# A change to a kernel

A Trainium2 kernel in Tile for eight cores. Each change is traced through the code before it is run; then its result is given, and at the end why.

## The inputs

From the reference program:

~~~python
kernel_name = 'mk_adj_resnorm_d2_adj_r2_6a0649'
~~~

The reference program's inputs, by name, type and shape, before any split over the cores:

~~~text
x: bfloat16 [2048, 256]
adj: bfloat16 [2048, 2048]
L1_gnn_W_sa: bfloat16 [256, 256]
L1_gnn_a_sa: bfloat16 [1, 512]
L1_gnn_W_gcnb: bfloat16 [256, 256]
L1_gnn_b_gcnb: bfloat16 [256]
L1_gnn_Wa: bfloat16 [1, 512]
L1_gnn_ba: bfloat16 [1]
L1_gnn_Wb: bfloat16 [1, 512]
L1_gnn_bb: bfloat16 [1]
~~~

## The kernel

This version passes the check below.

~~~python
from concourse import bass, mybir
from concourse.libnrt import PhysicalAddress, get_dma_mask_from_physical, logical_to_physical_core_id
F32 = mybir.dt.float32
BF16 = mybir.dt.bfloat16
ALU = mybir.AluOpType
ACT = mybir.ActivationFunctionType
ENG = mybir.EngineType
PSUM = bass.MemoryType.PSUM
GROUPS = [list(range(8))]
D = 256
PIECES = ((0, 0, 64), (0, 64, 128), (1, 0, 64), (1, 64, 128))
def input_shard_spec():
    return {"adj": (("core_a", "core_b", "hbm"), None)}
def kernel(tc, ins, outs):
    nc = tc.nc
    x, adj = ins["x"], ins["adj"]
    W_sa, a_sa = ins["L1_gnn_W_sa"], ins["L1_gnn_a_sa"]
    W_g, b_g = ins["L1_gnn_W_gcnb"], ins["L1_gnn_b_gcnb"]
    Wa, ba, Wb, bb = ins["L1_gnn_Wa"], ins["L1_gnn_ba"], ins["L1_gnn_Wb"], ins["L1_gnn_bb"]
    out = outs[0]
    V, S, G, T = nc.vector, nc.scalar, nc.gpsimd, nc.tensor
    AX = mybir.AxisListType.X
    with tc.tile_pool(name="c", bufs=1) as cp, tc.tile_pool(name="w", bufs=2) as wp, tc.tile_pool(
        name="ps", bufs=1, space=PSUM
    ) as pp, tc.manual_schedule(engines={ENG.PE, ENG.DVE, ENG.Activation, ENG.SP, ENG.Pool}):
        a0c = [cp.tile([128, 512], BF16, name=f"a0c{c}") for c in range(4)]
        a1h = [cp.tile([128, 1024], BF16, name=f"a1h{c}") for c in range(2)]
        a_nat = [[a[:] for a in a0c], [a1h[c // 2][:, (c % 2) * 512 : (c % 2 + 1) * 512] for c in range(4)]]
        m_nat = [[cp.tile([128, 512], BF16, name=f"m_nat{t}{c}") for c in range(4)] for t in range(2)]
        x_sb = [cp.tile([128, 4, 257], BF16, name=f"x_sb{c}") for c in range(4)]
        x_loc = cp.tile([128, 2, D], BF16, name="x_loc")
        wsa = cp.tile([128, 2, D], BF16, name="wsa")
        wsaT = cp.tile([128, 2, D], BF16, name="wsaT")
        wg = cp.tile([128, 2, 258], BF16, name="wg")
        wr2 = cp.tile([128, 2, 2], BF16, name="wr2")
        bg_row = cp.tile([1, 258], BF16, name="bg_row")
        a_row = cp.tile([1, 512], BF16, name="a_row")
        a_rep = cp.tile([128, 4, 128], BF16, name="a_rep")
        ones_m = cp.tile([128, 128], BF16, name="ones_m")
        ident = cp.tile([128, 128], BF16, name="ident")
        eps = cp.tile([128, 2], F32, name="eps")
        NH = cp.tile([128, 1], F32, name="NH")
        warm = cp.tile([128, 512], BF16, name="warm")
        dummy = cp.tile([128, 1], F32, name="dummy")
        at = cp.tile([128, 16, 256], BF16, name="at")
        nt = cp.tile([128, 16, 256], BF16, name="nt")
        edge = cp.tile([128, 16, 256], BF16, name="edge")
        eraw = cp.tile([128, 16, 256], BF16, name="eraw")
        sl_sb = cp.tile([128, 256], F32, name="sl_sb")
        et = cp.tile([128, 16, 256], BF16, name="et")
        x1p = [cp.tile([128, 258], BF16, name=f"x1p{t}") for t in range(2)]
        x1a = [cp.tile([128, 8, 130], BF16, name=f"x1a{t}") for t in range(2)]
        x1b = [cp.tile([128, 8, 128], BF16, name=f"x1b{t}") for t in range(2)]
        x1t = cp.tile([128, 2, 256], BF16, name="x1t")
        sr = [x1a[t][:, :, 0:2].bitcast(F32) for t in range(2)]
        msr = [cp.tile([128, 8, 1], F32, name=f"msr{t}") for t in range(2)]
        th = cp.tile([128, 2, 2], F32, name="th")
        sg = cp.tile([128, 2, 2], F32, name="sg")
        sgb = cp.tile([128, 2], F32, name="sgb")
        isg = cp.tile([128, 2], F32, name="isg")
        den = cp.tile([128, 2], F32, name="den")
        ca = cp.tile([128, 2], F32, name="ca")
        wl_rep = cp.tile([128, 2, 128], BF16, name="wl_rep")
        pe = cp.tile([128, 2], F32, name="pe")
        uA = cp.tile([128, 2, 256], BF16, name="uA")
        dj = cp.tile([128, 2], F32, name="dj")
        hp = [cp.tile([128, 258], BF16, name=f"hp{t}") for t in range(2)]
        hg = [cp.tile([128, 8, 258], BF16, name=f"hg{t}") for t in range(2)]
        o_loc = [cp.tile([128, D], BF16, name=f"o_loc{t}") for t in range(2)]
        og = [cp.tile([128, 8, D], BF16, name=f"og{t}") for t in range(2)]
        V.memset(warm[:], 0.0)
        for c in range(4):
            V.memset(x_sb[c][:, :, 256:257], 1.0)
        V.memset(eps[:], 1e-5)
        V.memset(NH[:], -0.5)
        for t in range(2):
            V.memset(hp[t][:, 256:258], 1.0)
        V.memset(og[1][:], 0.0)
        xv = x.rearrange("(c q p) d -> c p q d", p=128, q=4)
        def load_a0(eng, c):
            eng.dma_start(a_nat[0][c], adj[0:128, c * 512 : (c + 1) * 512])
        def load_a1(eng, c):
            eng.dma_start(a1h[c][:], adj[128:256, c * 1024 : (c + 1) * 1024])
        def load_x(eng, c):
            eng.dma_start(x_sb[c][:, :, 0:256], xv[c])
        load_a0(nc.sync, 0)
        load_a0(S, 2)
        load_a0(nc.sync, 1)
        load_a0(S, 3)
        S.preload_act_table_set("natural_log_exp_and_others")
        load_a1(nc.sync, 0)
        load_a1(nc.sync, 1)
        load_x(nc.sync, 0)
        load_x(nc.sync, 1)
        nc.sync.dma_start(wsa[:], W_sa.rearrange("(k p) d -> p k d", p=128))
        load_x(nc.sync, 2)
        load_x(nc.sync, 3)
        pid = nc.sync.partition_id()
        nc.sync.dma_start(x_loc[:], x[bass.ds(pid * 256, 256), :].rearrange("(t p) d -> p t d", t=2))
        G.dma_start(a_row[:], a_sa[:, :])
        G.memset(ident[:], 1.0)
        G.affine_select(
            out=ident[:], in_=ident[:], pattern=[[1, 128]], compare_op=ALU.is_equal, fill=0.0, base=0,
            channel_multiplier=-1,
        )
        G.memset(ones_m[:], 1.0)
        G.memset(og[0][:], 0.0)
        coll = tc.collective(
            replica_groups=GROUPS,
            shared_outs=[x1a[0][:], x1b[0][:], x1a[1][:], x1b[1][:], hg[0][:], hg[1][:], og[0][:], og[1][:]], sems=10,
        )
        cc = coll.__enter__()
        nc.sync.dma_start(wg[:, :, 0:256], W_g.rearrange("(k p) d -> p k d", p=128))
        with nc.allow_non_contiguous_dma(reason="tiny"):
            for n, W in ((0, Wa), (1, Wb)):
                wv = W.rearrange("o (h k p) -> (o p) h k", p=128, k=2)
                nc.sync.dma_start(wg[:, :, 256 + n], wv[:, 0, :])
                nc.sync.dma_start(wr2[:, :, n], wv[:, 1, :])
            nc.sync.dma_start(bg_row[:, 0:256], b_g.rearrange("(o n) -> o n", o=1))
            nc.sync.dma_start(bg_row[:, 256:257], ba.rearrange("(o n) -> o n", o=1))
            nc.sync.dma_start(bg_row[:, 257:258], bb.rearrange("(o n) -> o n", o=1))
        def bank(name, n, dt=F32):
            return pp.tile([128, 512], dt, name=name, tag=f"b{n}")
        def warmup(n, w):
            for _ in range(n):
                T.matmul(w, warm[:, 0:128], warm[:, 0 : w.shape[-1]], start=True, stop=True, skip_group_check=True)
        trs, trs_at = {}, {}
        def a_tr(t, g, n, eng=S):
            tr = bank(f"tr{t}{g}", n)
            trs[t, g] = tr
            for q in range(4):
                T.matmul(
                    tr[:, q * 128 : (q + 1) * 128], a_nat[t][g][:, q * 128 : (q + 1) * 128], ident[:],
                    start=(q == 0), stop=(q == 3), skip_group_check=True,
                )
            js, sl = slice(4 * g, 4 * g + 4), slice(t * 128, (t + 1) * 128)
            trs_at[t, g] = lambda e: (e.copy if e is S else e.tensor_copy)(
                at[:, js, sl], tr[:].rearrange("p (q i) -> p q i", q=4)
            )
            if eng is not None:
                trs_at[t, g](eng)
        def m_tr(t, g, eng):
            tr = trs[t, g]
            for q in range(4):
                T.matmul(
                    tr[:, q * 128 : (q + 1) * 128], m_nat[t][g][:, q * 128 : (q + 1) * 128], dg[t][:],
                    start=False, stop=(q == 3), skip_group_check=True,
                )
            js, sl = slice(4 * g, 4 * g + 4), slice(t * 128, (t + 1) * 128)
            src = tr[:].rearrange("p (q i) -> p q i", q=4)
            if eng is S:
                S.copy(nt[:, js, sl], src)
            else:
                V.tensor_copy(nt[:, js, sl], src)
        def mm1(t, g):
            for q in range(4):
                j = 4 * g + q
                T.matmul(
                    acc[t][:, 0:257], nt[:, j, t * 128 : (t + 1) * 128], x_sb[g][:, q, :],
                    start=(j == 0), stop=(j == 15),
                )
        srl = [x1p[t][:, 0:2].bitcast(F32) for t in range(2)]
        cn = [cp.tile([128, 4], F32, name=f"cn{t}") for t in range(2)]
        dg = [cp.tile([128, 128], BF16, name=f"dg{t}") for t in range(2)]
        rr = [cp.tile([128, 1], F32, name=f"rr{t}") for t in range(2)]
        def count(t, c):
            V.tensor_scalar(
                out=m_nat[t][c][:], in0=a_nat[t][c], scalar1=0.0, scalar2=0.0, op0=ALU.is_gt, op1=ALU.add,
                accum_out=cn[t][:, c : c + 1],
            )
        def ratio(t):
            cj = wp.tile([128, 4], F32, name="cj")
            cm = wp.tile([128, 1], F32, name="cm")
            V.tensor_scalar(
                out=cj[:], in0=cn[t][:], scalar1=2.5e-25, scalar2=0.0, op0=ALU.max, op1=ALU.add, accum_out=cm[:]
            )
            G.tensor_tensor(out=rr[t][:], in0=cm[:], in1=NH[:], op=ALU.pow)
        def diag(t):
            V.tensor_scalar(out=dg[t][:], in0=ident[:], scalar1=rr[t][:], scalar2=None, op0=ALU.mult)
        def big(t, g, eng=V):
            js, sl = slice(4 * g, 4 * g + 4), slice(t * 128, (t + 1) * 128)
            if eng is V:
                eng.tensor_scalar(
                    out=edge[:, js, sl], in0=at[:, js, sl], scalar1=0.0, scalar2=None, op0=ALU.not_equal
                )
            else:
                eng.tensor_scalar(
                    out=edge[:, js, sl], in0=at[:, js, sl], scalar1=0.0, scalar2=0.0, op0=ALU.is_equal,
                    op1=ALU.is_equal,
                )
        def ln1(t, fill=()):
            w = wp.tile([128, D], F32, name="w")
            deg = acc[t][:, 256:257]
            V.scalar_tensor_tensor(
                out=w[:], in0=x_loc[:, t, :], scalar=deg, in1=acc[t][:, 0:256], op0=ALU.mult, op1=ALU.add
            )
            e2 = wp.tile([128, 1], F32, name="e2")
            V.tensor_scalar(out=e2[:], in0=deg, scalar1=deg, scalar2=1e-5, op0=ALU.mult, op1=ALU.mult)
            st = wp.tile([128, 6], F32, name="st")
            mv = wp.tile([128, 2], F32, name="mv")
            V.bn_stats(out=st[:], in_=w[:])
            V.bn_aggr(out=mv[:], in_=st[:])
            for f in fill:
                f()
            lv = wp.tile([128, 1], F32, name="lv")
            rs = wp.tile([128, 1], F32, name="rs")
            S.activation(lv[:], mv[:, 1:2], ACT.Ln, bias=e2[:])
            S.activation(rs[:], lv[:], ACT.Exp, scale=-0.5)
            dot = wp.tile([128, 1], F32, name="dot")
            junk = wp.tile([128, D], F32, name="junk")
            V.scalar_tensor_tensor(
                out=junk[:], in0=w[:], scalar=mv[:, 0:1], in1=mi[:, 0:256], op0=ALU.subtract, op1=ALU.mult,
                accum_out=dot[:],
            )
            V.tensor_scalar(
                out=x1p[t][:, 2:258], in0=w[:], scalar1=mv[:, 0:1], scalar2=rs[:], op0=ALU.subtract, op1=ALU.mult
            )
            V.tensor_scalar(out=srl[t], in0=dot[:], scalar1=rs[:], scalar2=None, op0=ALU.mult)
        incs = {}
        def send(s, dst, src):
            incs[s] = incs.get(s, 0) + cc.remote_dma_broadcast_einops(
                dst, src, remote_sem=cc.sems[s], repeat="R p f -> S p R f"
            )
        def left_a(t):
            sl = slice(t * 128, (t + 1) * 128)
            tx = bank("tx", 5 if t == 0 else 4, BF16)
            for k in range(2):
                T.transpose(tx[:, k * 128 : (k + 1) * 128], x1p[t][:, 2 + k * 128 : 130 + k * 128], ident[:])
            (S.copy if t == 0 else V.tensor_copy)(x1t[:, :, sl], tx[:, 0:256].rearrange("p (k i) -> p k i", k=2))
        def left_b(t):
            for k in range(2):
                T.matmul(
                    sl_ps[:, t * 128 : (t + 1) * 128], wl_rep[:, k, :], x1t[:, k, t * 128 : (t + 1) * 128],
                    start=(k == 0), stop=(k == 1), skip_group_check=True,
                )
        def left_c(t):
            S.copy(sl_sb[:, t * 128 : (t + 1) * 128], sl_ps[:, t * 128 : (t + 1) * 128])
        wps = bank("wps", 0)
        warmup(4, wps[:])
        warmup(1, wps[:, 0:128])
        arp = bank("arp", 0)
        for g in (0, 2, 1, 3):
            a_tr(0, g, 1 + g)
            count(0, g)
        ratio(0)
        for b in range(4):
            T.matmul(
                arp[:, b * 128 : (b + 1) * 128], a_row[0:1, b * 128 : (b + 1) * 128], ones_m[0:1, :],
                start=(b == 0), stop=(b == 3), skip_group_check=True,
            )
        S.copy(a_rep[:], arp[:].rearrange("p (q i) -> p q i", q=4))
        count(1, 0)
        diag(0)
        big(0, 0, G)
        a_tr(1, 0, 6, eng=None)
        a_tr(1, 1, 5, eng=None)
        count(1, 1)
        count(1, 2)
        a_tr(1, 2, 7, eng=None)
        m_tr(0, 0, S)
        m_tr(0, 1, V)
        m_tr(0, 2, S)
        m_tr(0, 3, S)
        count(1, 3)
        ratio(1)
        big(0, 1, G)
        acc = [bank("acc0", 0), None]
        mm1(0, 0)
        a_tr(1, 3, 1, eng=None)
        wtp = bank("wtp", 2, BF16)
        for b in range(2):
            for k in range(2):
                T.transpose(
                    wtp[:, (2 * b + k) * 128 : (2 * b + k + 1) * 128], wsa[:, k, b * 128 : (b + 1) * 128], ident[:]
                )
        trs_at[1, 0](V)
        diag(1)
        trs_at[1, 1](V)
        S.copy(wsaT[:], wtp[:].rearrange("p (b d) -> p b d", b=2))
        trs_at[1, 2](S)
        trs_at[1, 3](S)
        big(1, 0, G)
        mm1(0, 1)
        mm1(0, 2)
        big(0, 2)
        m_tr(1, 0, V)
        mm1(0, 3)
        mi = bank("mi", 3)
        for b in range(2):
            T.matmul(mi[:, 0:256], a_rep[:, 2 + b, :], wsaT[:, b, :], start=(b == 0), stop=(b == 1))
        m_tr(1, 1, S)
        m_tr(1, 2, S)
        ln1(0, [lambda: m_tr(1, 3, V)])
        big(0, 3)
        acc[1] = bank("acc1", 6)
        mm1(1, 0)
        mm1(1, 1)
        mm1(1, 2)
        mm1(1, 3)
        send(0, x1a[0][:].bitcast(F32), x1p[0][:, 0:130].bitcast(F32))
        send(1, x1b[0][:], x1p[0][:, 130:258])
        def decay(t):
            S.activation(dj[:, t : t + 1], srl[t], ACT.Exp, scale=-0.01)
            S.activation(hp[t][:, 256:257], srl[t], ACT.Exp, scale=-0.01)
        phs = [None, None]
        def project(t):
            ph = phs[t] = bank("ph", 2)
            for k in range(2):
                T.matmul(
                    ph[:, 0:256], x1t[:, k, t * 128 : (t + 1) * 128], wsa[:, k, :], start=(k == 0), stop=(k == 1)
                )
        def share(t):
            S.activation(hp[t][:, 0:256], phs[t][:, 0:256], ACT.Copy, scale=dj[:, t : t + 1])
        left_a(0)
        wlp = bank("wlp", 4)
        for k in range(2):
            for b in range(2):
                T.matmul(
                    wlp[:, k * 128 : (k + 1) * 128], wsaT[:, b, k * 128 : (k + 1) * 128], a_rep[:, b, :],
                    start=(b == 0), stop=(b == 1),
                )
        S.copy(wl_rep[:], wlp[:, 0:256].rearrange("p (k d) -> p k d", k=2))
        decay(0)
        fbs = [bank("fb0", 1), bank("fb1", 7)]
        for t in range(2):
            T.matmul(fbs[t][:, 0:258], ones_m[0:1, :], bg_row[:], start=True, stop=False, skip_group_check=True)
        project(0)
        sl_ps = bank("sl_ps", 5)
        left_b(0)
        UA = bank("UA", 0)
        def xs(t, r, k):
            return x1a[t][:, r, 2:130] if k == 0 else x1b[t][:, r, :]
        def mma(t, k):
            for r in range(8):
                T.matmul(
                    UA[:, k * 256 : (k + 1) * 256], xs(t, r, k), at[:, 2 * r + t, :],
                    start=(t == 0 and r == 0 and k == 0), stop=(t == 1 and r == 7), skip_group_check=True,
                )
        opened = set()
        def mme(t, h, rs, stop=False):
            for r in rs:
                T.matmul(
                    UE[h][:, 0:257], et[:, 2 * r + t, h * 128 : (h + 1) * 128], hg[t][:, r, 0:257],
                    start=h not in opened, stop=stop and r == rs[-1], skip_group_check=True,
                )
                opened.add(h)
        def escale(t):
            G.tensor_scalar(out=msr[t][:], in0=sr[t], scalar1=-0.99, scalar2=None, op0=ALU.mult)
        def eexp(t, r, lo=0, hi=256):
            j = 2 * r + t
            S.activation(eraw[:, j, lo:hi], sl_sb[:, lo:hi], ACT.Exp, bias=msr[t][:, r, :], scale=-0.99)
        def emin(t, r, n=1, lo=0, hi=256):
            js = slice(2 * r + t, 2 * (r + n - 1) + t + 1, 2)
            V.tensor_tensor(out=et[:, js, lo:hi], in0=eraw[:, js, lo:hi], in1=edge[:, js, lo:hi], op=ALU.min)
        scs = {}
        def esum(t, r):
            sc = scs[t, r] = wp.tile([128, 2, 256], F32, name="sc2", bufs=3)
            for q in range(2):
                V.tensor_scalar(
                    out=sc[:, q, :], in0=sl_sb[:], scalar1=sr[t][:, r + q, :], scalar2=0.0, op0=ALU.add, op1=ALU.max
                )
        def esum_pool(t, r, n, lo, hi):
            sc = scs[t, r] = wp.tile([128, n, hi - lo], F32, name="sc4", bufs=1)
            G.tensor_tensor(
                out=sc[:], in0=sl_sb[:, lo:hi].rearrange("p (o i) -> p o i", o=1).to_broadcast([128, n, hi - lo]),
                in1=sr[t][:, r : r + n, :].to_broadcast([128, n, hi - lo]), op=ALU.add,
            )
        def eexp2(t, r, n=2, lo=0, hi=256):
            js = slice(2 * r + t, 2 * (r + n - 1) + t + 1, 2)
            S.activation(eraw[:, js, lo:hi], scs[t, r][:], ACT.Exp, scale=-0.99)
        def emul(t, r):
            js = slice(2 * r + t, 2 * r + t + 3, 2)
            G.tensor_tensor(out=et[:, js, :], in0=eraw[:, js, :], in1=edge[:, js, :], op=ALU.mult)
        for i, ap in ((0, x1a[0]), (1, x1b[0])):
            cc.wait_inc(cc.sems[i], incs[i], acquire=[ap[:]])
        def mma_k(t, k, rs):
            for r in rs:
                T.matmul(
                    UA[:, k * 256 : (k + 1) * 256], xs(t, r, k), at[:, 2 * r + t, :],
                    start=(t == 0 and r == 0 and k == 0), stop=(t == 1 and r == 7), skip_group_check=True,
                )
        mma_k(0, 0, range(0, 8))
        escale(0)
        ln1(1)
        left_c(0)
        share(0)
        for r in range(4):
            eexp(0, r, 0, 128)
        send(3, x1a[1][:].bitcast(F32), x1p[1][:, 0:130].bitcast(F32))
        send(4, x1b[1][:], x1p[1][:, 130:258])
        send(2, hg[0][:], hp[0][:])
        left_a(1)
        mma_k(0, 1, range(0, 3))
        big(1, 1)
        big(1, 2)
        big(1, 3)
        left_b(1)
        left_c(1)
        decay(1)
        project(1)
        for i, ap in ((3, x1a[1]), (4, x1b[1]), (2, hg[0])):
            cc.wait_inc(cc.sems[i], incs[i], acquire=[ap[:]])
        mma_k(0, 1, range(3, 8))
        slc = bank("slc", 3)
        for t in range(2):
            for k in range(2):
                T.matmul(
                    slc[:, t : t + 1], x1t[:, k, t * 128 : (t + 1) * 128], wl_rep[:, k, 0:1],
                    start=(t == 0 and k == 0), stop=(k == 1), skip_group_check=True,
                )
        for t in range(2):
            for k in range(2):
                T.matmul(
                    fbs[t][:, 256:258], x1t[:, k, t * 128 : (t + 1) * 128], wr2[:, k, :], start=False, stop=False,
                    skip_group_check=True,
                )
        mma(1, 0)
        mma(1, 1)
        UE = [bank("UE0", 6), bank("UE1", 4)]
        emin(0, 0, 4, 0, 128)
        esum_pool(0, 0, 4, 128, 256)
        share(1)
        send(5, hg[1][:], hp[1][:])
        cc.wait_inc(cc.sems[5], incs[5], acquire=[hg[1][:]])
        escale(1)
        esum(0, 4)
        eexp2(0, 4)
        emul(0, 4)
        esum(0, 6)
        eexp2(0, 0, 4, 128, 256)
        eexp2(0, 6)
        emul(0, 6)
        esum(1, 4)
        emin(0, 0, 4, 128, 256)
        esum(1, 6)
        eexp(1, 0)
        eexp(1, 1)
        eexp2(1, 4)
        emul(1, 4)
        S.activation(pe[:], slc[:, 0:2], ACT.Exp, scale=0.01)
        V.tensor_copy(uA[:], UA[:].rearrange("p (k i) -> p k i", k=2))
        emin(1, 0, 2)
        eexp(1, 2)
        eexp(1, 3)
        eexp2(1, 6)
        emin(1, 2, 2)
        emin(1, 6, 2)
        mme(0, 0, (0, 1, 2, 3, 4, 5, 6, 7))
        mme(0, 1, (0, 1, 2, 3))
        for t in range(2):
            sl = slice(t * 128, (t + 1) * 128)
            for k in range(2):
                T.matmul(
                    fbs[t][:, 0:258], uA[:, k, sl], wg[:, k, :], start=False, stop=(k == 1), skip_group_check=True
                )
        mme(1, 0, (0, 1, 4, 5, 2, 3, 6, 7), stop=True)
        mme(0, 1, (4, 5, 6, 7))
        mme(1, 1, (0, 1, 4, 5, 2, 3, 6, 7), stop=True)
        for t in range(2):
            S.activation(th[:, t, :], fbs[t][:, 256:258], ACT.Exp, scale=-1.0)
        S.activation(dummy[:], eps[:, 0:1], ACT.Tanh)
        V.tensor_scalar(out=pe[:], in0=pe[:], scalar1=1e-5, scalar2=None, op0=ALU.mult)
        V.tensor_scalar(out=sg[:], in0=th[:], scalar1=1e15, scalar2=1.0, op0=ALU.min, op1=ALU.add)
        V.reciprocal(sgb[:], sg[:, :, 1])
        V.tensor_scalar(out=isg[:], in0=sg[:, :, 0], scalar1=2.0, scalar2=None, op0=ALU.mult)
        t1s = [wp.tile([128, D], F32, name=f"t1{t}") for t in range(2)]
        def other(t):
            if t == 0:
                V.tensor_scalar(
                    out=t1s[t][:], in0=fbs[t][:, 0:256], scalar1=sgb[:, t : t + 1], scalar2=0.5, op0=ALU.mult,
                    op1=ALU.mult,
                )
            else:
                V.tensor_scalar(
                    out=t1s[t][:], in0=fbs[t][:, 0:256], scalar1=sgb[:, t : t + 1], scalar2=0.5, op0=ALU.mult,
                    op1=ALU.mult,
                )
        other(0)
        y2s, mvs, rss = [None, None], [None, None], [None, None]
        def weight(t):
            V.scalar_tensor_tensor(
                out=den[:, t : t + 1], in0=UE[t][:, 256:257], scalar=pe[:, t : t + 1], in1=isg[:, t : t + 1],
                op0=ALU.add, op1=ALU.mult,
            )
            V.reciprocal(ca[:, t : t + 1], den[:, t : t + 1])
        def mix(t):
            t2 = wp.tile([128, D], F32, name="t2")
            V.scalar_tensor_tensor(
                out=t2[:], in0=t1s[t][:], scalar=den[:, t : t + 1], in1=UE[t][:, 0:256], op0=ALU.mult, op1=ALU.add
            )
            y2s[t] = t2
        def gate(t):
            t3 = wp.tile([128, D], F32, name="t3")
            S.activation(t3[:], y2s[t][:], ACT.Tanh, scale=ca[:, t : t + 1])
            y2s[t] = t3
        def residual(t):
            y2 = wp.tile([128, D], F32, name="y2")
            V.scalar_tensor_tensor(
                out=y2[:], in0=y2s[t][:], scalar=0.5, in1=x1p[t][:, 2:258], op0=ALU.mult, op1=ALU.add
            )
            y2s[t] = y2
        def moments(t):
            st = wp.tile([128, 6], F32, name="st2")
            mvs[t] = wp.tile([128, 2], F32, name="mv2")
            V.bn_stats(out=st[:], in_=y2s[t][:])
            if t == 0:
                weight(1)
            V.bn_aggr(out=mvs[t][:], in_=st[:])
            rss[t] = wp.tile([128, 1], F32, name="rs2")
            if t == 0:
                v = wp.tile([128, 1], F32, name="v2")
                V.tensor_scalar(out=v[:], in0=mvs[t][:, 1:2], scalar1=1e-5, scalar2=None, op0=ALU.add)
                G.tensor_tensor(out=rss[t][:], in0=v[:], in1=NH[:], op=ALU.pow)
            else:
                sd = wp.tile([128, 1], F32, name="sd2")
                S.activation(sd[:], mvs[t][:, 1:2], ACT.Sqrt, bias=eps[:, 0:1])
                def late():
                    V.reciprocal(rss[t][:], sd[:])
                return late
        def finish(t):
            V.tensor_scalar(
                out=o_loc[t][:], in0=y2s[t][:], scalar1=mvs[t][:, 0:1], scalar2=rss[t][:], op0=ALU.subtract,
                op1=ALU.mult,
            )
        weight(0)
        mix(0)
        gate(0)
        other(1)
        residual(0)
        moments(0)
        mix(1)
        gate(1)
        S.activation(dummy[:], eps[:, 0:1], ACT.Sqrt)
        finish(0)
        residual(1)
        moments(1)()
        finish(1)
        for arm in tc.SwitchCoreId([ENG.Pool]):
            me = arm.logical % 8
            dst = logical_to_physical_core_id(arm.logical - me, arm.node_id_4, trn_type="TRN2")
            pa = PhysicalAddress.from_phys(dst, node_id=arm.node_id_4)
            mask = get_dma_mask_from_physical(arm.pa.phys % 128, dst)
            for i, (t, lo, hi) in enumerate(PIECES):
                cc.remote_dma(
                    og[t][lo:hi, me, :], o_loc[t][lo:hi, :], remote_sem=cc.sems[6 + i], pid=pa.pnc,
                    routing_id=pa.rid, dma_engine_mask=mask,
                )
            if me == 0:
                total = 0
                for r in range(8):
                    src = logical_to_physical_core_id(arm.logical - me + r, arm.node_id_4, trn_type="TRN2")
                    total += bin(get_dma_mask_from_physical(src, dst)).count("1")
                for i, (t, lo, hi) in enumerate(PIECES):
                    cc.wait_inc(cc.sems[6 + i], total, acquire=[og[t][lo:hi]])
        coll.__exit__(None, None, None)
        ov = out.rearrange("(r t p) d -> t p r d", p=128, t=2)
        for t, lo, hi in PIECES:
            nc.sync.dma_start(ov[t][lo:hi], og[t][lo:hi])
~~~

## The check

Each version is built for the chip and then run in the instruction-level simulator with its race detector on. The run must end, and the outputs must be finite and agree with the reference within bounds. A version can fail by a data race, a semaphore race, a deadlock, NaN or inf, wrong values, a read of memory that it has not written, or a refusal by the build. The simulator fills memory that was never written with NaN and refuses most reads of bytes that still belong to an earlier tile. Tile gives a tile its slot at its first write; tiles of one tag take their slots in the order in which the code first writes them, while other ready work may be reordered; a deadlock over slots is found when the kernel is built.

## Change 1, to the kernel above

~~~diff
--- before.py
+++ after.py
@@ -440,12 +440,10 @@
         S.activation(pe[:], slc[:, 0:2], ACT.Exp, scale=0.01)
         V.tensor_copy(uA[:], UA[:].rearrange("p (k i) -> p k i", k=2))
         emin(1, 0, 2)
+        V.tensor_scalar(out=pe[:], in0=pe[:], scalar1=1e-5, scalar2=None, op0=ALU.mult)
         eexp(1, 2)
         eexp(1, 3)
-        eexp2(1, 6)
-        emin(1, 2, 2)
-        emin(1, 6, 2)
-        mme(0, 0, (0, 1, 2, 3, 4, 5, 6, 7))
+        mme(0, 0, (0, 1, 2, 3, 4, 5))
         mme(0, 1, (0, 1, 2, 3))
         for t in range(2):
             sl = slice(t * 128, (t + 1) * 128)
@@ -453,29 +451,30 @@
                 T.matmul(
                     fbs[t][:, 0:258], uA[:, k, sl], wg[:, k, :], start=False, stop=(k == 1), skip_group_check=True
                 )
-        mme(1, 0, (0, 1, 4, 5, 2, 3, 6, 7), stop=True)
-        mme(0, 1, (4, 5, 6, 7))
-        mme(1, 1, (0, 1, 4, 5, 2, 3, 6, 7), stop=True)
+        mme(0, 0, (6, 7))
+        mme(1, 0, (0, 1))
+        mme(0, 1, (4, 5))
+        mme(1, 0, (2, 3))
+        mme(0, 1, (6, 7))
+        mme(1, 0, (4, 5, 6, 7), stop=True)
+        mme(1, 1, (0, 1, 2, 3, 4, 5, 6, 7), stop=True)
         for t in range(2):
             S.activation(th[:, t, :], fbs[t][:, 256:258], ACT.Exp, scale=-1.0)
+        eexp2(1, 6)
         S.activation(dummy[:], eps[:, 0:1], ACT.Tanh)
-        V.tensor_scalar(out=pe[:], in0=pe[:], scalar1=1e-5, scalar2=None, op0=ALU.mult)
+        t1s = [wp.tile([128, D], F32, name=f"t1{t}") for t in range(2)]
+        def other(t):
+            V.tensor_scalar(
+                out=t1s[t][:], in0=fbs[t][:, 0:256], scalar1=sgb[:, t : t + 1], scalar2=0.5, op0=ALU.mult,
+                op1=ALU.mult,
+            )
         V.tensor_scalar(out=sg[:], in0=th[:], scalar1=1e15, scalar2=1.0, op0=ALU.min, op1=ALU.add)
+        emin(1, 2, 2)
         V.reciprocal(sgb[:], sg[:, :, 1])
         V.tensor_scalar(out=isg[:], in0=sg[:, :, 0], scalar1=2.0, scalar2=None, op0=ALU.mult)
-        t1s = [wp.tile([128, D], F32, name=f"t1{t}") for t in range(2)]
-        def other(t):
-            if t == 0:
-                V.tensor_scalar(
-                    out=t1s[t][:], in0=fbs[t][:, 0:256], scalar1=sgb[:, t : t + 1], scalar2=0.5, op0=ALU.mult,
-                    op1=ALU.mult,
-                )
-            else:
-                V.tensor_scalar(
-                    out=t1s[t][:], in0=fbs[t][:, 0:256], scalar1=sgb[:, t : t + 1], scalar2=0.5, op0=ALU.mult,
-                    op1=ALU.mult,
-                )
         other(0)
+        emin(1, 6, 2)
+        other(1)
         y2s, mvs, rss = [None, None], [None, None], [None, None]
         def weight(t):
             V.scalar_tensor_tensor(
@@ -502,10 +501,14 @@
         def moments(t):
             st = wp.tile([128, 6], F32, name="st2")
             mvs[t] = wp.tile([128, 2], F32, name="mv2")
-            V.bn_stats(out=st[:], in_=y2s[t][:])
             if t == 0:
                 weight(1)
+            V.bn_stats(out=st[:], in_=y2s[t][:])
             V.bn_aggr(out=mvs[t][:], in_=st[:])
+            if t == 0:
+                mix(1)
+                gate(1)
+                S.activation(dummy[:], eps[:, 0:1], ACT.Sqrt)
             rss[t] = wp.tile([128, 1], F32, name="rs2")
             if t == 0:
                 v = wp.tile([128, 1], F32, name="v2")
@@ -525,14 +528,10 @@
         weight(0)
         mix(0)
         gate(0)
-        other(1)
         residual(0)
         moments(0)
-        mix(1)
-        gate(1)
-        S.activation(dummy[:], eps[:, 0:1], ACT.Sqrt)
+        residual(1)
         finish(0)
-        residual(1)
         moments(1)()
         finish(1)
         for arm in tc.SwitchCoreId([ENG.Pool]):
~~~

### Trace

1. The hunks, in order.
 - Hunk 1a: the `pe` scaling by 1e-5 on DVE moves up, to just after `emin(1, 0, 2)`. Buffer `pe`.
 - Hunk 1b: `eexp2(1, 6)`, `emin(1, 2, 2)` and `emin(1, 6, 2)` leave the place before the `mme` calls. Buffers `eraw`, `et`, `edge`, and the `sc2` tile of (1, 6).
 - Hunk 1c: `mme(0, 0, ...)` is cut to r = 0..5, with (6, 7) moved after the `fbs` matmuls. Banks b6 (UE0), b1 and b7 (fbs).
 - Hunk 2a: the remaining `mme` calls are split and interleaved. Banks b6 and b4; reads of `et` and `hg`.
 - Hunk 2b: `eexp2(1, 6)` returns after the two `th` activations, `emin(1, 2, 2)` after `sg`, and `emin(1, 6, 2)` after `other(0)`.
 - Hunk 2c: `t1s` and `other` are defined earlier with one body; `other(1)` follows `emin(1, 6, 2)`.
 - Hunk 3: in `moments(0)`, `weight(1)` goes before `bn_stats`, and `mix(1)`, `gate(1)` and the Sqrt dummy move in.
 - Hunk 4: those calls leave the main line, and `residual(1)` goes before `finish(0)`.

2. The `pe` move. The writer is `S.activation(pe[:], slc[:, 0:2], ACT.Exp, scale=0.01)`, which still precedes the scaling. The first later reader is `weight(0)`, with `scalar=pe[:, t : t + 1]`. There is one scaling before and one after the change. Closed: the values of `pe` are the same.

3. The accumulation flags. `mme` uses `start=h not in opened` and `stop=stop and r == rs[-1]`. The first h = 0 call is `mme(0, 0, (0, ..., 5))`, so its r = 0 matmul opens UE0 in b6. The first h = 1 call is `mme(0, 1, (0, 1, 2, 3))`, which opens UE1 in b4.
 For h = 0 the t = 0 trips are 6 + 2 = 8, and the t = 1 trips are (0, 1), (2, 3), (4, 5, 6, 7) = 8, with stop at r = 7.
 For h = 1 the t = 0 trips are 4 + 2 + 2 = 8 and the t = 1 trips are 8, with stop at r = 7.
 The two groups are in separate banks, so neither start clears the other's bits; `fbs` is in b1 and b7. All 32 matmuls remain, each once. The sums have the right terms if their operands are ready.

4. Are the operands ready? Each matmul reads `et[:, 2 * r + t, h * 128 : (h + 1) * 128]`. The writers of `et` in code order, with j indices:
 - `emin(0, 0, 4, 0, 128)` and `emin(0, 0, 4, 128, 256)`: the slice is 0 to 7 by 2, so j = 0, 2, 4, 6, both halves.
 - `emul(0, 4)`: slice(8, 11, 2), so j = 8, 10.
 - `emul(0, 6)`: slice(12, 15, 2), so j = 12, 14.
 - `emul(1, 4)`: slice(9, 12, 2), so j = 9, 11.
 - `emin(1, 0, 2)`: slice(1, 4, 2), so j = 1, 3.
 - `emin(1, 2, 2)`: slice(5, 8, 2), so j = 5, 7, now after every `mme`.
 - `emin(1, 6, 2)`: slice(13, 16, 2), so j = 13, 15, now after every `mme`.
 No other line writes `et`; no memset covers it.

5. The reads in the new PE order; `mme(0, 1, (6, 7))`, between `mme(1, 0, (2, 3))` and `mme(1, 0, (4, 5, 6, 7), stop=True)`, reads j = 12, 14, written.
 - `mme(0, 0, (0..5))`: j = 0, 2, 4, 6, 8, 10, all written earlier.
 - `mme(0, 1, (0, 1, 2, 3))`: j = 0, 2, 4, 6 in columns 128:256, written earlier.
 - `mme(0, 0, (6, 7))`: j = 12, 14, written.
 - `mme(1, 0, (0, 1))`: j = 1, 3, written.
 - `mme(0, 1, (4, 5))`: j = 8, 10, written.
 - `mme(1, 0, (2, 3))`: j = 5, 7. The only writer is `emin(1, 2, 2)`, which comes later in the code, after `sg`.
 - `mme(1, 0, (4, 5, 6, 7), stop=True)`: j = 9, 11 are written, while j = 13, 15 have only `emin(1, 6, 2)`, later still.
 - `mme(1, 1, ...)` meets both gaps again in columns 128:256.

6. Could the framework make these matmuls wait for the later writes? Dependencies are taken from the access history as instructions are traced. At `mme(1, 0, (2, 3))` that history holds no write to j = 5 or 7, so no read-after-write edge arises. The later `emin(1, 2, 2)` meets an earlier reader and receives a write-after-read edge, which makes it wait for the matmul. The order is thus fixed the wrong way round. The `mme` call is plain Python that emits its matmuls immediately, so no deferral exists as there is with `fill` in `ln1`.

7. What is in those bytes? `et` is one tile of pool `c`, `bufs=1`, allocated by its own name, with no loop reuse in the kernel. Columns j = 5, 7, 13, 15 are 256 bf16 each per partition, never written by then. The simulator holds NaN there. The stationary operand of the r = 2, t = 1 matmul is therefore unwritten memory, on every core and every schedule. The Trainium skill's page on TensorE gives a matmul as `lhsT.T @ rhs`, so such an operand reaches the outputs of UE0; 0 times NaN would not rescue it. The fault is the read itself; any NaN in `den`, `y2` and the output follows from it.

8. Is there a cycle that stops the run sooner? `th` waits for the `fbs` matmuls, which precede the second batch of `mme` on PE. `eexp2(1, 6)` follows `th` on ScalarE. `emin(1, 6, 2)` waits for `eexp2(1, 6)` and, by write-after-read, for `mme`. PE waits for none of these. Slots of `sc2` with bufs=3: `esum(0, 4)`, `esum(0, 6)`, `esum(1, 4)`, `esum(1, 6)`. The fourth needs the release of (0, 4) by `eexp2(0, 4)`, which is earlier. The longer life of (1, 6) blocks no later `sc2` tile. No cycle appears.

9. The tail. `mix(1)` writes the second `t2`, and `gate(1)` the second `t3`, with bufs=2. `weight(1)` still precedes `mix(1)`. `y2s[0]` is the residual when `bn_stats` reads it, since `mix(1)` only sets index 1. `residual(1)` takes the second `y2` while `finish(0)` reads the first. `rss[0]` is written by GpSimd pow from SBUF operands before `finish(0)`. `sgb` is written before `other(0)` and `other(1)`. No new operand form or engine is used. This closes.

10. Weighing. The rearranged tail and PSUM groups hold. The certain fault is at `mme(1, 0, (2, 3))`, which reads `et` planes 5 and 7 before `emin(1, 2, 2)`; planes 13 and 15 follow. The edges that exist order the read before the write, so this is no data race, and the failure is expected as a read of memory never written. Should the simulator let the read through, NaN in the output would be the second appearance of the same fault.

Verdict before the run: it reads memory that it has not written, or goes out of bounds (chance of passing: 3 in 100).

### Result

The version read memory that it had not written, or went out of bounds.

~~~text
concourse.bass_interp.WorkerFailure: Worker process crashed during simulation: 1 (exit code 1), 3 (exit code 1), 6 (exit code 1)
Worker 1 raised RuntimeError: Attempt to read data for sbuf tensor et_142 (id: 43) accessed memory that's uninitialized
(The other workers' errors are in this exception's `raised`, and on stderr.)
~~~

## Trying a fix

Step 5 found it: the message's `et_142` is tile `et`, whose planes 5, 7, 13 and 15 are read before `emin(1, 2, 2)` and `emin(1, 6, 2)`. The message names no plane. The repair must trace those writes first, keeping their late DVE places and the new PE order.

~~~diff
--- before.py
+++ after.py
@@ -455,8 +455,4 @@
         mme(1, 0, (0, 1))
         mme(0, 1, (4, 5))
-        mme(1, 0, (2, 3))
-        mme(0, 1, (6, 7))
-        mme(1, 0, (4, 5, 6, 7), stop=True)
-        mme(1, 1, (0, 1, 2, 3, 4, 5, 6, 7), stop=True)
         for t in range(2):
             S.activation(th[:, t, :], fbs[t][:, 256:258], ACT.Exp, scale=-1.0)
@@ -475,4 +471,8 @@
         other(0)
         emin(1, 6, 2)
+        mme(1, 0, (2, 3))
+        mme(0, 1, (6, 7))
+        mme(1, 0, (4, 5, 6, 7), stop=True)
+        mme(1, 1, (0, 1, 2, 3, 4, 5, 6, 7), stop=True)
         other(1)
         y2s, mvs, rss = [None, None], [None, None], [None, None]
~~~

Every `et` plane now has its writer before its reader in the code, so the matmuls wait for DVE. Each group still has 16 matmuls, with its stop last and before `weight(0)`. The new waits close no cycle: `th`, `sg`, `other(0)` and both `emin` calls need only the earlier `fbs` matmuls from PE. No tile is added. A second fault in the reordered tail, hidden until now, is the remaining risk and looks small. Chance of passing: 94 in 100.

The patched version passed the check.

The run confirms that the patched version, which was not run on a chip, passes the check. The patch cures the fault: each `mme` call now follows the writers of its planes in the code. It adds no surplus order, because the TensorE sequence is unchanged, and it gives up neither the late `emin` calls nor the rearranged tail. No run tested the tail hunks alone, so they are not proven separately. The code shows no other place to mend.

## Why change 1 failed

The rule is Tile's: dependencies follow the access history as instructions are traced, so a reader traced first gets no wait on a later writer. Before the change, `emin(1, 2, 2)` and `emin(1, 6, 2)` both stood above the first `mme` call, which gave every reader its wait.

A chip would be harmed too (not run). By the TensorE page of the Trainium skill a matmul computes `lhsT.T @ rhs`, so whatever bytes lay in those planes of `et` would be multiplied with `hg` and summed into UE0 and UE1, and the output would be wrong unless those bytes happened to be the right ones.

The trace in hindsight. Steps 4 and 5 decided it: they listed the writers of `et` by plane and then walked the new PE order. Step 6 gave the reason that no wait could rescue the reads. Recounted, the slices `slice(5, 8, 2)` and `slice(13, 16, 2)` and the 8 + 8 matmuls per half hold. The result settles the order doubt of step 10: the unwritten read is refused, and NaN never has to reach an output. Steps 8 and 9 found no second fault in the slots or the tail; the patched version, which keeps those edits, passed. One slip is in step 4, whose list is not quite in code order: `emin(0, 0, 4, 128, 256)` comes after `emul(0, 6)`. Nothing turns on it, since both still precede every `mme`.

To carry over. When elementwise writers are moved later in a traced kernel, list which planes each writer fills and check that every matmul reading a plane still comes after its writer in the code, since a reader traced first gets no wait on it.
